# TensorE program clean-up: per-tile helpers moved out of the step function, start-up waits trimmed, id-row constants renumbered

A Trainium2 kernel in raw Bass, reviewed for correctness before it was run.

## The reference

~~~python
import numpy as np
import jax
import jax.numpy as jnp
def _softmax(x, axis=-1):
    return jax.nn.softmax(x, axis=axis)
def _gelu(x):
    return jax.nn.gelu(x, approximate=True)
def _silu(x):
    return jax.nn.silu(x)
def _sigmoid(x):
    return jax.nn.sigmoid(x)
def _layernorm(x, axis=-1, eps=1e-05):
    m = jnp.mean(x, axis=axis, keepdims=True)
    v = jnp.var(x, axis=axis, keepdims=True)
    return (x - m) / jnp.sqrt(v + eps)
def _scatter_add(tgt, idx, src, axis=0):
    return tgt.at[idx].add(src)
def _segment_sum(src, seg, n):
    return jax.ops.segment_sum(src, seg, n)
kernel_name = 'mk_cond_resid_d4_seqx_r4_4a1b00'
def setup_inputs(seed: int=0):
    np.random.seed(seed)
    _w = jnp.asarray
    def _rec_inputs():
        import jax
        import jax.numpy as jnp
        _rk = jax.random.key(seed)
        x = -0.000125 + 0.9999 * jax.random.normal(jax.random.fold_in(_rk, 1), (64, 64, 1024), jnp.float32)
        _lenS = 64 - jax.random.randint(jax.random.fold_in(_rk, 7), (64,), 0, max(1, 64 // 4) + 1, jnp.int32)
        _lenS2 = 64 - jax.random.randint(jax.random.fold_in(_rk, 8), (64,), 0, max(1, 64 // 4) + 1, jnp.int32)
        itok_B_0_7 = jax.random.randint(jax.random.fold_in(_rk, 11), (64,), 0, 8, jnp.int32)
        itok_B_0_15 = jax.random.randint(jax.random.fold_in(_rk, 12), (64,), 0, 16, jnp.int32)
        itok_B_4_50 = jax.random.randint(jax.random.fold_in(_rk, 13), (64,), 4, 51, jnp.int32)
        itok_B_0_23 = jax.random.randint(jax.random.fold_in(_rk, 14), (64,), 0, 24, jnp.int32)
        return (x, itok_B_0_7, itok_B_0_15, itok_B_4_50, itok_B_0_23)
    x, itok_B_0_7, itok_B_0_15, itok_B_4_50, itok_B_0_23 = _rec_inputs()
    def _L0_cond_setup():
        import jax, jax.numpy as jnp
        import numpy as np
        TOP_K = 2
        LANG_BIAS = 5.0
        SCALING = 32.0 / 16.0
        LANGUAGE_PAD_ID = -1
        key = jax.random.key(seed)
        ks = jax.random.split(key, 6)
        B, T, D, O, E, R = (4, 512, 1024, 1024, 8, 16)
        x = jax.random.normal(ks[0], (B, T, D), dtype=jnp.float32)
        language_ids = jax.random.randint(ks[1], (B,), 0, E).astype(jnp.int64)
        W = jax.random.normal(ks[2], (O, D), dtype=jnp.float32) * (1.0 / np.sqrt(D))
        Wr = jax.random.normal(ks[3], (E, D), dtype=jnp.float32) * (1.0 / np.sqrt(D))
        A = jax.random.normal(ks[4], (E, R, D), dtype=jnp.float32) * (1.0 / np.sqrt(D))
        Bm = jax.random.normal(ks[5], (O, R), dtype=jnp.float32) * 0.0
        Bm = jnp.broadcast_to(Bm, (E, O, R)) + jax.random.normal(ks[5], (E, O, R), dtype=jnp.float32) * 0.02
        return {'x': x, 'language_ids': language_ids, 'W': W, 'Wr': Wr, 'A': A, 'B': Bm}
    _L0_cond_all = _L0_cond_setup()
    _L0_cond_in = {k: v for k, v in _L0_cond_all.items() if k in ('W', 'Wr', 'A', 'B')}
    del _L0_cond_all
    def _L1_cond_setup():
        import jax, jax.numpy as jnp
        import numpy as np
        B, C, T = (64, 64, 1024)
        S, D = (16, 64)
        key = jax.random.key(seed)
        k1, k2, k3 = jax.random.split(key, 3)
        x = jax.random.normal(k1, (B, C, T), dtype=jnp.float32)
        condition = jax.random.randint(k2, (B,), 0, S, dtype=jnp.int64)
        bound = float(np.sqrt(6.0 / C))
        weights = jax.random.uniform(k3, (S, C, D), dtype=jnp.float32, minval=-bound, maxval=bound)
        return {'x': x, 'condition': condition, 'weights': weights}
    _L1_cond_all = _L1_cond_setup()
    _L1_cond_in = {k: v for k, v in _L1_cond_all.items() if k in ('weights',)}
    del _L1_cond_all
    def _L2_cond_setup():
        import jax, jax.numpy as jnp
        import numpy as np
        RANK = 16
        ALPHA = 16.0
        SCALING = ALPHA / RANK
        key = jax.random.key(seed)
        k1, k2, k3, k4 = jax.random.split(key, 4)
        batch, n_tok, d_in, d_out, n_adapters, rank = (8, 512, 1024, 1024, 64, RANK)
        x = jax.random.normal(k1, (batch, n_tok, d_in), dtype=jnp.float32)
        A = jax.random.normal(k2, (n_adapters, d_out, rank), dtype=jnp.float32) * 0.02
        B = jax.random.normal(k3, (n_adapters, rank, d_in), dtype=jnp.float32)
        adapter_ids = jax.random.randint(k4, (batch,), 0, n_adapters, dtype=jnp.int32)
        return {'x': x, 'A': A, 'B': B, 'adapter_ids': adapter_ids}
    _L2_cond_all = _L2_cond_setup()
    _L2_cond_in = {k: v for k, v in _L2_cond_all.items() if k in ('A', 'B')}
    del _L2_cond_all
    def _L3_cond_setup():
        import jax, jax.numpy as jnp
        import numpy as np
        R = 16
        ALPHA = 32
        SCALING = ALPHA / R
        SLOTS = 32
        IN_F = 1024
        OUT_F = 1024
        B, T = (8, 256)
        key = jax.random.key(seed)
        k1, k2, k3, k4, k5, k6 = jax.random.split(key, 6)
        x = jax.random.normal(k1, (B, T, IN_F), dtype=jnp.float32)
        adapter_mapping = jax.random.randint(k2, (B,), 0, SLOTS, dtype=jnp.int32)
        W = jax.random.normal(k3, (OUT_F, IN_F), dtype=jnp.float32) * 0.02
        b = jax.random.normal(k4, (OUT_F,), dtype=jnp.float32) * 0.02
        lora_As = jax.random.normal(k5, (SLOTS, IN_F, R), dtype=jnp.float32) * 0.02
        lora_Bs = jax.random.normal(k6, (SLOTS, R, OUT_F), dtype=jnp.float32) * 0.02
        return {'x': x, 'adapter_mapping': adapter_mapping, 'W': W, 'b': b, 'lora_As': lora_As, 'lora_Bs': lora_Bs}
    _L3_cond_all = _L3_cond_setup()
    _L3_cond_in = {k: v for k, v in _L3_cond_all.items() if k in ('W', 'b', 'lora_As', 'lora_Bs')}
    del _L3_cond_all
    return {'x': x, 'itok_B_0_7': itok_B_0_7, 'itok_B_0_15': itok_B_0_15, 'itok_B_4_50': itok_B_4_50, 'itok_B_0_23': itok_B_0_23, 'L0_cond_W': _L0_cond_in['W'], 'L0_cond_Wr': _L0_cond_in['Wr'], 'L0_cond_A': _L0_cond_in['A'], 'L0_cond_B': _L0_cond_in['B'], 'L1_cond_weights': _L1_cond_in['weights'], 'L2_cond_A': _L2_cond_in['A'], 'L2_cond_B': _L2_cond_in['B'], 'L3_cond_W': _L3_cond_in['W'], 'L3_cond_b': _L3_cond_in['b'], 'L3_cond_lora_As': _L3_cond_in['lora_As'], 'L3_cond_lora_Bs': _L3_cond_in['lora_Bs']}
def reference(x, itok_B_0_7, itok_B_0_15, itok_B_4_50, itok_B_0_23, L0_cond_W, L0_cond_Wr, L0_cond_A, L0_cond_B, L1_cond_weights, L2_cond_A, L2_cond_B, L3_cond_W, L3_cond_b, L3_cond_lora_As, L3_cond_lora_Bs):
    import jax
    import jax.numpy as jnp
    def _L0_cond_ref(x, language_ids, W, Wr, A, B):
        import jax, jax.numpy as jnp
        import numpy as np
        TOP_K = 2
        LANG_BIAS = 5.0
        SCALING = 32.0 / 16.0
        LANGUAGE_PAD_ID = -1
        base = jnp.einsum('btd,od->bto', x, W)
        E = Wr.shape[0]
        logits = jnp.einsum('btd,ed->bte', x.astype(jnp.float32), Wr.astype(jnp.float32))
        expert_targets = language_ids
        valid = expert_targets >= 0
        tgt = jnp.where(valid, expert_targets, 0)
        bias = jax.nn.one_hot(tgt, E, dtype=logits.dtype) * LANG_BIAS
        bias = jnp.where(valid[:, None], bias, 0.0)
        logits = logits + bias[:, None, :]
        topw, topi = jax.lax.top_k(logits, TOP_K)
        weights = jax.nn.softmax(topw, axis=-1)
        gates = jnp.sum(jax.nn.one_hot(topi, E, dtype=weights.dtype) * weights[..., None], axis=-2)
        gates = gates.astype(x.dtype)
        h = jnp.einsum('btd,erd->bter', x, A)
        lora_out = jnp.einsum('bter,bte,eor->bto', h, gates, B)
        return base + SCALING * lora_out
    def _L1_cond_ref(x, condition, weights):
        import jax, jax.numpy as jnp
        import numpy as np
        B, C, T = (64, 64, 1024)
        S, D = (16, 64)
        W = weights[condition]
        return jnp.einsum('bct,bcd->bdt', x, W)
    def _L2_cond_ref(x, A, B, adapter_ids):
        import jax, jax.numpy as jnp
        import numpy as np
        RANK = 16
        ALPHA = 16.0
        SCALING = ALPHA / RANK
        B_req = B[adapter_ids]
        A_req = A[adapter_ids]
        Bx = jnp.einsum('bni,bri->bnr', x, B_req)
        out = jnp.einsum('bnr,bor->bno', Bx, A_req)
        return out * SCALING
    def _L3_cond_ref(x, adapter_mapping, W, b, lora_As, lora_Bs):
        import jax, jax.numpy as jnp
        import numpy as np
        R = 16
        ALPHA = 32
        SCALING = ALPHA / R
        SLOTS = 32
        IN_F = 1024
        OUT_F = 1024
        B, T = (8, 256)
        base_out = jnp.einsum('bti,oi->bto', x, W) + b
        A = lora_As[adapter_mapping]
        Bm = lora_Bs[adapter_mapping]
        lora_h = jnp.einsum('bti,bir->btr', x, A)
        lora_out = jnp.einsum('btr,bro->bto', lora_h, Bm)
        return base_out + lora_out * SCALING
    x = x + _L0_cond_ref(x, itok_B_0_7, L0_cond_W, L0_cond_Wr, L0_cond_A, L0_cond_B)
    x = x + _L1_cond_ref(x, itok_B_0_15, L1_cond_weights)
    x = x + _L2_cond_ref(x, L2_cond_A, L2_cond_B, itok_B_4_50)
    x = x + _L3_cond_ref(x, itok_B_0_23, L3_cond_W, L3_cond_b, L3_cond_lora_As, L3_cond_lora_Bs)
    return x
_drawn_inputs = setup_inputs
def setup_inputs(seed=0):
    import zlib
    import numpy as np
    out = dict(_drawn_inputs(seed))
    spreads = {}
    factors = {'L0_cond_Wr': 5.323, 'L3_cond_b': 24.923}
    for name, (base, spread) in spreads.items():
        noise = np.random.default_rng([zlib.crc32(name.encode()), seed]).standard_normal(out[name].shape)
        drawn = base * np.exp(spread * noise) if base else spread * noise
        out[name] = jnp.asarray(drawn.astype(out[name].dtype))
    for name, factor in factors.items():
        out[name] = (out[name] * factor).astype(out[name].dtype)
    return out
~~~

## The kernel before

This version passed the check below.

~~~python
import numpy as np
import concourse.bass as bass
from concourse import mybir
from contextlib import ExitStack
P = 128
TOKENS = 128
HALF = 512
def done(t):
    return t + 1
def at(i, n):
    return isinstance(i, int) and i == n
def wait(engine, sem, value):
    if isinstance(value, int) and value <= 0:
        return
    engine.wait_ge(sem, value)
class Piece:
    def __init__(self, shared, start, end):
        self.x = slice(start, end)
        lead = shared if start == 0 else 0
        self.own = slice(lead, lead + end - start)
        self.bank = slice(0, lead + end - start)
        self.w = slice(0 if start == 0 else shared + start, shared + end)
def cut(shared, edges):
    return [Piece(shared, a, b) for a, b in zip(edges, edges[1:])]
class Chain:
    def __init__(self, engine, sem, n):
        self.engine, self.sem, self.n, self.at = engine, sem, n, 0
    def begin(self, t):
        self.t, self.at = t, 0
    def link(self, instruction):
        self.at += 1
        assert self.at <= self.n
        instruction.then_inc(self.sem, 1)
        self.engine.wait_ge(self.sem, self.t * self.n + self.at)
def build(nc, x, W0, A0, Wr, B0, Wc, A2, B2, W3, bias3, A3, B3, lang_ids, ids, out):
    F32, F32R, I32, U32 = mybir.dt.float32, mybir.dt.float32r, mybir.dt.int32, mybir.dt.uint32
    ACT = mybir.ActivationFunctionType
    ALU = mybir.AluOpType
    TILES = x.shape[0]
    KB = W0.shape[1]
    D = W0.shape[2]
    RANK = B2.shape[3]
    EXPERTS = Wr.shape[2]
    ER = EXPERTS * RANK
    BT = TOKENS // Wc.shape[1]
    TB = Wc.shape[1]
    BR = BT * RANK
    BANDS = P // BR
    HL = ER + EXPERTS
    HALVES = D // HALF
    D3W = 2 * BR
    PIECES0 = cut(HL, (0, 256, 640, D))
    PIECES3 = cut(D3W, (0, 320, 672, D))
    KH = KB // HALVES
    LANG_BIAS, SCALE0, SCALE3 = 5.0, 2.0, 2.0
    STAGES = 4
    CH_W0, CH_B0, CH_W3, CHUNKS = 0, KB, KB + 1, 2 * KB + 1
    LANG, COND, AD2, AD3 = range(4)
    ctx = ExitStack()
    with ctx:
        def sb(name, shape, dt=F32):
            return ctx.enter_context(nc.sbuf_tensor(name, shape, dt))
        def pair(name, shape):
            return [sb(f"{name}_hi", shape, F32R), sb(f"{name}_lo", shape, F32R)]
        X3_HI, X3_LO, UP3, OUTB = range(CHUNKS - STAGES, CHUNKS)
        stage = [None] * STAGES
        with ExitStack() as stage_ctx:
            for n in (X3_HI, X3_LO, UP3, OUTB):
                stage[n % STAGES] = stage_ctx.enter_context(nc.sbuf_tensor(f"stage{n % STAGES}", [P, D], F32))
        x3 = pair("x3", [P, KB, TOKENS])
        up3 = sb("up3", [P, D], F32R)
        outb = sb("outb", [P, D])
        w0 = pair("w0", [P, KB, HL + D])
        b0 = pair("b0", [P, D])
        w3 = [sb("w3_hi", [P, KB, D3W + D], F32R),
              sb("w3_lo", [P, KB, D], F32R)]
        d3 = w3[0][:, :, 0:D3W].rearrange("p k (c b r) -> p k c b r", c=2, b=BT)
        bias_row = sb("bias_row", [P, D])
        xraw = sb("xraw", [P, KB, TOKENS])
        xT = pair("xT", [P, KB, TOKENS])
        with nc.sbuf_tensor("x1", [P, D], F32) as x1:
            pass
        x2 = pair("x2", [P, D])
        upraw = sb("upraw", [P, D])
        up2raw, up3raw = upraw[0:BR, :], upraw[BR:2 * BR, :]
        up2 = sb("up2", [P, D], F32R)
        d2raw = sb("d2raw", [P, BT, KB, RANK])
        d3raw = sb("d3raw", [P, BT, KB, RANK])
        d2 = sb("d2", [P, KB, 2, BT, RANK], F32R)
        mixraw = sb("mixraw", [P, P])
        mix = sb("mix", [P, P])
        wrraw = sb("wrraw", [P, KB, EXPERTS])
        ident = sb("ident", [P, P])
        ids_sb = sb("ids_sb", [1, 3 * TILES * BT], I32)
        lang_sb = sb("lang_sb", [P, TILES * BT], I32)
        lang_f = sb("lang_f", [P, TILES])
        own_batch = sb("own_batch", [BR, BT, TB])
        iota_e = sb("iota_e", [P, EXPERTS])
        rbias = sb("rbias", [P, TILES, EXPERTS])
        hpart = sb("hpart", [P, BR])
        hsum = sb("hsum", [P, BT, RANK])
        hstack = sb("hstack", [P, BANDS, BT, RANK], F32R)
        h2 = sb("h2", [BR, TOKENS])
        h2T = sb("h2T", [P, TOKENS], F32R)
        h3T = sb("h3T", [P, TOKENS], F32R)
        hg = sb("hg", [P, EXPERTS, RANK])
        hgT = pair("hgT", [P, TOKENS])
        lg = sb("lg", [P, EXPERTS])
        top = sb("top", [P, 8])
        topi = sb("topi", [P, 8], U32)
        topf = sb("topf", [P, 2])
        gdiff = sb("gdiff", [P, 1])
        gexp = sb("gexp", [P, 1])
        gden = sb("gden", [P, 1])
        grec = sb("grec", [P, 1])
        gw = sb("gw", [P, 2])
        gsel = sb("gsel", [P, 2, EXPERTS])
        gates = sb("gates", [P, EXPERTS])
        def bank(name):
            return ctx.enter_context(nc.psum_tensor(name, [P, HALF], F32))
        ps_x1 = [bank(f"ps_x1_{n}") for n in range(len(PIECES0))]
        ps_x23 = [bank(f"ps_x23_{h}") for h in range(HALVES)]
        ps_out = [bank(f"ps_out_{n}") for n in range(len(PIECES3))]
        ps_hl, ps_d3 = ps_x1[0], ps_out[0]
        ps_h3T, ps_hgT = ps_x1[2], ps_out[1]
        hi, lo = 0, 1
        def ps_h2(t):
            return ps_out[2] if at(t, 0) else ps_x1[1]
        def sem(name):
            return ctx.enter_context(nc.semaphore(name))
        def sems(name, n=HALVES):
            return [sem(f"{name}{h}") for h in range(n)]
        ld_x, ld_mix, ld_d2, ld_up2, ld_d3, ld_up3 = map(sem, ("ld_x", "ld_mix", "ld_d2", "ld_up2", "ld_d3", "ld_up3"))
        ld_ids, ld_lang, ld_bias, ld_a0, ld_wr = map(sem, ("ld_ids", "ld_lang", "ld_bias", "ld_a0", "ld_wr"))
        ld_stage = [sem(f"ld_stage{s}") for s in range(STAGES)]
        st_out = sem("st_out")
        pe_hl, pe_xT, pe_hgT, pe_d2, pe_d3, pe_h3T = map(sem, ("pe_hl", "pe_xT", "pe_hgT", "pe_d2", "pe_d3", "pe_h3T"))
        pe_x2, pe_x3 = map(sems, ("pe_x2", "pe_x3"))
        pe_x1, pe_out = sems("pe_x1", len(PIECES0)), sems("pe_out", len(PIECES3))
        act_w, act_w0d, act_x, act_exp, act_d2, act_up2, act_d3, act_up3, act_hgT, act_fold, act_h2T, act_h3T = map(
            sem, ("act_w", "act_w0d", "act_x", "act_exp", "act_d2", "act_up2", "act_d3", "act_up3", "act_hgT", "act_fold", "act_h2T", "act_h3T"))
        act_x2, act_x3 = map(sems, ("act_x2", "act_x3"))
        act_x1 = sems("act_x1", len(PIECES0))
        dve_w, dve_w0d, dve_x, dve_diff, dve_hg, dve_up2, dve_d3, dve_up3, dve_hgT, dve_d2, dve_own, dve_h2T, dve_h3 = map(
            sem, ("dve_w", "dve_w0d", "dve_x", "dve_diff", "dve_hg", "dve_up2", "dve_d3", "dve_up3", "dve_hgT", "dve_d2", "dve_own", "dve_h2T", "dve_h3"))
        dve_x2, dve_x3 = map(sems, ("dve_x2", "dve_x3"))
        dve_out = sems("dve_out", len(PIECES3))
        pool_const, pool_w, pool_lo, pool_mix = map(sem, ("pool_const", "pool_w", "pool_lo", "pool_mix"))
        ch_setup, ch_gate, ch_h2, ch_h3 = map(sem, ("ch_setup", "ch_gate", "ch_h2", "ch_h3"))
        PLAN = {"hgT 0": 1, "x1 0": 1, "x2 0": 1, "up2 0": 1, "h2 0": 1, "gates 1": 1, "hgT 1": 2}
        assert sum(PLAN.values()) == KB
        POOL_LO = (CH_B0, CH_W3, CH_W3 + 2, CH_W3 + 4)
        def split_done(n):
            own = n in POOL_LO
            return pool_lo if own else dve_w, sum((m in POOL_LO) == own for m in range(n + 1))
        def planned(stage):
            first = CH_W3
            for name, n in PLAN.items():
                if name == stage:
                    return range(first, first + n)
                first += n
            return ()
        CONSTS = 8
        def steps(engine, step):
            for i in (0, 1):
                step(i, True, i > 0, True)
            with engine.Fori(2, TILES - 1) as i:
                step(i, True, True, True)
            step(TILES - 1, True, True, False)
            step(TILES, False, True, False)
        def split_parts(n):
            if n < CH_B0:
                return w0[lo][:, n, HL:], w0[hi][:, n, HL:]
            if n == CH_B0:
                return b0[lo][:, :], b0[hi][:, :]
            return w3[lo][:, n - CH_W3, :], w3[hi][:, n - CH_W3, D3W:]
        block = ctx.enter_context(nc.Block())
        @block.sync
        def _(sp):
            ids_at = ids_sb[:, :].rearrange("o (w t b) -> o w t b", w=3, b=BT)
            def load_x(t):
                wait(sp, dve_x, done(t - 1))
                sp.dma_start(xraw[:, :, :], x[t]).then_inc(ld_x, 16)
            def index(which, t, b, n):
                return sp.value_load(ids_at[0:1, which - 1, t, b:b + 1], min_val=0, max_val=n - 1)
            def load_chosen(t, which, table, into, free, arrived):
                chosen = [index(which, t, b, table.shape[0]) for b in range(BT)]
                wait(sp, free, done(t - 1))
                for b in range(BT):
                    sp.dma_start(into(b), table[chosen[b]]).then_inc(arrived, 16)
            def load_mix(t):
                load_chosen(t, COND, Wc, lambda b: mixraw[b * TB:(b + 1) * TB, b * TB:(b + 1) * TB], pool_mix, ld_mix)
            def load_down(t, which, raw, table, free, arrived):
                load_chosen(t, which, table, lambda b: raw[:, b, :, :], free, arrived)
            def load_up(t, which, raw, table, free, arrived):
                load_chosen(t, which, table, lambda b: raw[b * RANK:(b + 1) * RANK, :], free, arrived)
            def load_chunk(n):
                if n >= STAGES:
                    wait(sp, *split_done(n - STAGES))
                src = W0[:, n] if n < CH_B0 else B0 if n == CH_B0 else W3[:, n - CH_W3]
                sp.dma_start(stage[n % STAGES][:, :], src).then_inc(ld_stage[n % STAGES], 16)
            load_x(0)
            sp.dma_start(lang_sb[:, :], lang_ids[None, :].to_broadcast([P, TILES * BT])).then_inc(ld_lang, 16)
            sp.dma_start(upraw[:, :].rearrange("p (k e) -> p k e", k=KB), A0).then_inc(ld_a0, 16)
            sp.dma_start(wrraw[:, :, :], Wr).then_inc(ld_wr, 16)
            sp.dma_start(ids_sb[:, :], ids[None, :]).then_inc(ld_ids, 16)
            for n in range(CH_W3):
                load_chunk(n)
            load_x(1)
            load_chunk(CH_W3)
            wait(sp, ld_ids, 16)
            wait(sp, pool_const, CONSTS)
            load_mix(0)
            load_down(0, AD2, d2raw, B2, dve_d2, ld_d2)
            load_chunk(CH_W3 + 1)
            wait(sp, dve_w0d, 1)
            load_up(0, AD2, up2raw, A2, dve_up2, ld_up2)
            load_chunk(CH_W3 + 2)
            load_down(0, AD3, d3raw, A3, dve_d3, ld_d3)
            load_chunk(CH_W3 + 3)
            def step(i, front, back, more):
                if front:
                    load_up(i, AD3, up3raw, B3, dve_up3, ld_up3)
                if at(i, 0):
                    for n in range(CH_W3 + STAGES, CHUNKS):
                        load_chunk(n)
                    sp.dma_start(bias_row[:, :], bias3[None, :].to_broadcast([P, D])).then_inc(ld_bias, 16)
                if more:
                    load_mix(i + 1)
                    load_down(i + 1, AD2, d2raw, B2, dve_d2, ld_d2)
                if more and not (isinstance(i, int) and i + 2 >= TILES):
                    load_x(i + 2)
                if more:
                    load_up(i + 1, AD2, up2raw, A2, dve_up2, ld_up2)
                    load_down(i + 1, AD3, d3raw, A3, dve_d3, ld_d3)
                if back:
                    for n, made in enumerate(dve_out):
                        wait(sp, made, done(i - 1))
                        if at(i, TILES) and n == 1:
                            cols = slice(0, PIECES3[n].x.stop)
                            sp.dma_start(out[i - 1][:, cols], outb[:, cols]).then_inc(st_out, 16)
                    cols = PIECES3[-1].x if at(i, TILES) else slice(0, D)
                    sp.dma_start(out[i - 1][:, cols], outb[:, cols]).then_inc(st_out, 16)
            for i in (0, 1):
                step(i, True, i > 0, True)
            with sp.Fori(2, TILES - 2) as i:
                step(i, True, True, True)
            step(TILES - 2, True, True, True)
            step(TILES - 1, True, True, False)
            step(TILES, False, True, False)
            wait(sp, st_out, 16 * (TILES + 1))
        @block.gpsimd
        def _(pool):
            chain = Chain(pool, pool_const, CONSTS)
            chain.begin(0)
            chain.link(nc.gpsimd.memset(ident[:, :], 0.0))
            chain.link(nc.gpsimd.affine_select(out=ident[:, :], in_=ident[:, :], compare_op=ALU.not_equal, fill=1.0, base=0,
                                               pattern=[[-1, P]], channel_multiplier=1))
            chain.link(nc.gpsimd.memset(mixraw[:, :], 0.0))
            chain.link(nc.gpsimd.iota(iota_e[:, :], pattern=[[1, EXPERTS]], base=0, channel_multiplier=0,
                                      allow_small_or_imprecise_dtypes=True))
            chain.link(nc.gpsimd.memset(hsum[:, :, :], 0.0))
            chain.link(nc.gpsimd.memset(own_batch[:, :, :], 1.0))
            chain.link(nc.gpsimd.affine_select(out=own_batch[:, :, :], in_=own_batch[:, :, :], compare_op=ALU.is_ge, fill=0.0,
                                               base=0, pattern=[[-RANK, BT], [0, TB]], channel_multiplier=1))
            chain.link(nc.gpsimd.affine_select(out=own_batch[:, :, :], in_=own_batch[:, :, :], compare_op=ALU.is_ge, fill=0.0,
                                               base=RANK - 1, pattern=[[RANK, BT], [0, TB]], channel_multiplier=-1))
            def add_identity(n):
                k = n - CH_W0 if n < CH_B0 else n - CH_W3
                own = slice(k * P, (k + 1) * P)
                s = stage[n % STAGES]
                wait(pool, ld_stage[n % STAGES], 16 * (n // STAGES + 1))
                nc.gpsimd.tensor_tensor(out=s[:, own], in0=s[:, own], in1=ident[:, :], op=ALU.add).then_inc(pool_w, 1)
            def lo_part(n):
                wait(pool, act_w, n + 1)
                dst, rounded = split_parts(n)
                nc.gpsimd.tensor_tensor(out=dst, in0=stage[n % STAGES][:, :], in1=rounded.bitcast(F32), op=ALU.subtract).then_inc(pool_lo, 1)
            def mix_identity(t):
                wait(pool, ld_mix, 16 * BT * done(t))
                wait(pool, pe_x2[1], done(t - 1))
                nc.gpsimd.tensor_tensor(out=mix[:, :], in0=mixraw[:, :], in1=ident[:, :], op=ALU.add).then_inc(pool_mix, 1)
            for k in range(KB):
                add_identity(CH_W0 + k)
            add_identity(CH_W3)
            if CH_B0 in POOL_LO:
                lo_part(CH_B0)
            mix_identity(0)
            for n in range(CH_W3 + 1, CHUNKS):
                add_identity(n)
                if n - 1 in POOL_LO:
                    lo_part(n - 1)
            mix_identity(1)
            with pool.Fori(2, TILES) as t:
                mix_identity(t)
        @block.scalar
        def _(act):
            def round_to(dst, src):
                return nc.scalar.activation(dst, src, ACT.Copy)
            def chunk_hi(n):
                if n == CH_B0:
                    wait(act, ld_stage[n % STAGES], 16 * (n // STAGES + 1))
                else:
                    wait(act, pool_w, n + 1 if n < CH_B0 else n)
                round_to(split_parts(n)[1], stage[n % STAGES][:, :]).then_inc(act_w, 1)
            def x_hi(t):
                wait(act, ld_x, 16 * done(t))
                wait(act, pe_xT, done(t - 1))
                round_to(xT[hi][:, :, :], xraw[:, :, :]).then_inc(act_x, 1)
            def down_hi(t, arrived, free, dst, raw, made):
                wait(act, arrived, 16 * BT * done(t))
                wait(act, free, done(t - 1))
                round_to(dst[:, :, hi, :, :].rearrange("p k b r -> p b k r"), raw[:, :, :, :]).then_inc(made, 1)
            def up_hi(t, arrived, free, dst, raw, made):
                wait(act, arrived, 16 * BT * done(t))
                wait(act, free, done(t - 1))
                for band in (0, 1):
                    last = round_to(dst[band * BR:(band + 1) * BR, :], raw)
                last.then_inc(made, 1)
            def split(stage):
                for n in planned(stage):
                    chunk_hi(n)
            x_hi(0)
            wait(act, ld_a0, 16)
            round_to(w0[hi][:, :, 0:ER], upraw[:, :].rearrange("p (k e) -> p k e", k=KB)).then_inc(act_w0d, 1)
            wait(act, ld_wr, 16)
            round_to(w0[hi][:, :, ER:HL], wrraw[:, :, :]).then_inc(act_w0d, 1)
            for n in range(CH_W0, CH_W3):
                chunk_hi(n)
            def step(i, front, back, more):
                f, b = i, i - 1
                if back and front and not at(i, 1):
                    up_hi(b, ld_up3, pe_out[-1], up3, up3raw, act_up3)
                if front:
                    wait(act, dve_diff, done(f))
                    nc.scalar.activation(gexp[:, :], gdiff[:, :], ACT.Exp).then_inc(act_exp, 1)
                    split(f"gates {i}")
                if at(i, 1):
                    wait(act, *split_done(X3_HI))
                if back:
                    for h in range(HALVES):
                        wait(act, pe_x3[h], done(b))
                        round_to(x3[hi][:, h * KH:(h + 1) * KH, :], ps_x23[h][:, :].rearrange("p (k t) -> p k t", k=KH)).then_inc(act_x3[h], 1)
                if front:
                    wait(act, pe_hgT, done(f))
                    round_to(hgT[hi][:, :], ps_hgT[:, 0:TOKENS]).then_inc(act_hgT, 1)
                    split(f"hgT {i}")
                    down_hi(f, ld_d2, pe_d2, d2, d2raw, act_d2)
                    for n, piece in enumerate(PIECES0):
                        wait(act, pe_x1[n], done(f))
                        round_to(x1[:, piece.x], ps_x1[n][:, piece.own]).then_inc(act_x1[n], 1)
                if more:
                    x_hi(i + 1)
                split(f"x1 {i}")
                if back and front:
                    up_hi(f, ld_up2, pe_x3[1], up2, up2raw, act_up2)
                if at(i, 1):
                    wait(act, *split_done(UP3))
                if back and (at(i, 1) or not front):
                    up_hi(b, ld_up3, pe_out[-1], up3, up3raw, act_up3)
                if front:
                    for h in range(HALVES):
                        wait(act, pe_x2[h], done(f))
                        round_to(x2[hi][:, h * HALF:(h + 1) * HALF], ps_x23[h][:, :]).then_inc(act_x2[h], 1)
                    split(f"x2 {i}")
                if back:
                    wait(act, pe_h3T, done(b))
                    round_to(h3T[:, :], ps_h3T[:, 0:TOKENS]).then_inc(act_h3T, 1)
                if front:
                    if at(i, 0):
                        up_hi(f, ld_up2, pe_x3[1], up2, up2raw, act_up2)
                    down_hi(f, ld_d3, pe_d3, d3, d3raw, act_d3)
                    split(f"up2 {i}")
                    wait(act, pe_d2, done(f))
                    round_to(h2[:, :], ps_h2(f)[BR:2 * BR, 0:TOKENS]).then_inc(act_fold, 1)
                    wait(act, dve_own, done(f))
                    for band in (0, 2):
                        last = round_to(h2T[band * BR:(band + 1) * BR, :], h2[:, :])
                    last.then_inc(act_h2T, 1)
                    split(f"h2 {i}")
            steps(act, step)
        @block.vector
        def _(dve):
            def rest(dst, src, rounded):
                return nc.vector.tensor_tensor(out=dst, in0=src, in1=rounded.bitcast(F32), op=ALU.subtract)
            def chunk_lo(n):
                if n in POOL_LO:
                    return
                wait(dve, act_w, n + 1)
                dst, rounded = split_parts(n)
                rest(dst, stage[n % STAGES][:, :], rounded).then_inc(dve_w, 1)
            def x_lo(t):
                wait(dve, act_x, done(t))
                rest(xT[lo][:, :, :], xraw[:, :, :], xT[hi][:, :, :]).then_inc(dve_x, 1)
            def down_lo(t, rounded, dst, raw, made):
                wait(dve, rounded, done(t))
                rest(dst[:, :, lo, :, :].rearrange("p k b r -> p b k r"), raw[:, :, :, :],
                     dst[:, :, hi, :, :].rearrange("p k b r -> p b k r")).then_inc(made, 1)
            def up_lo(t, rounded, dst, raw, beside, made):
                wait(dve, rounded, done(t))
                for band in (2, 3):
                    last = rest(dst[band * BR:(band + 1) * BR, :], raw, dst[beside * BR:(beside + 1) * BR, :])
                last.then_inc(made, 1)
            def h2_sum(t, chain):
                wait(dve, act_fold, done(t))
                chain.begin(t)
                chain.link(nc.vector.tensor_tensor(out=h2[:, :], in0=ps_h2(t)[0:BR, 0:TOKENS], in1=h2[:, :], op=ALU.add))
                nc.vector.tensor_tensor(out=h2[:, :], in0=h2[:, :], in1=own_batch[:, :, :].rearrange("p b t -> p (b t)"),
                                        op=ALU.mult).then_inc(dve_own, 1)
            def h2_lo(t):
                wait(dve, act_h2T, done(t))
                for band in (1, 3):
                    last = rest(h2T[band * BR:(band + 1) * BR, :], h2[:, :], h2T[0:BR, :])
                last.then_inc(dve_h2T, 1)
            def h3_stack(t, chain):
                wait(dve, pe_d3, done(t))
                chain.begin(t)
                chain.link(nc.vector.tensor_scalar(hpart[:, :], ps_d3[:, BR:2 * BR], SCALE3, None, ALU.mult))
                for b in range(BT):
                    rows, cols = slice(b * TB, (b + 1) * TB), slice(b * RANK, (b + 1) * RANK)
                    chain.link(nc.vector.scalar_tensor_tensor(out=hsum[rows, b, :], in0=ps_d3[rows, cols], scalar=SCALE3,
                                                              in1=hpart[rows, cols], op0=ALU.mult, op1=ALU.add))
                whole = hsum[:, None, :, :].to_broadcast([P, BANDS // 2, BT, RANK])
                chain.link(nc.vector.tensor_copy(hstack[:, 0::2, :, :], whole))
                nc.vector.tensor_tensor(out=hstack[:, 1::2, :, :], in0=whole, in1=hstack[:, 0::2, :, :].bitcast(F32),
                                        op=ALU.subtract).then_inc(dve_h3, 1)
            def gate(t, chain, meanwhile):
                wait(dve, pe_hl, done(t))
                chain.begin(t)
                chain.link(nc.vector.tensor_tensor(out=lg[:, :], in0=ps_hl[:, ER:HL], in1=rbias[:, t, :], op=ALU.add))
                meanwhile()
                chain.link(nc.vector.max(top[:, :], lg[:, :]))
                nc.vector.tensor_tensor(out=gdiff[:, :], in0=top[:, 1:2], in1=top[:, 0:1], op=ALU.subtract).then_inc(dve_diff, 1)
                chain.link(nc.vector.max_index(topi[:, :], top[:, :], lg[:, :]))
                chain.link(nc.vector.tensor_copy(topf[:, :], topi[:, 0:2]))
                wait(dve, act_exp, done(t))
                chain.link(nc.vector.tensor_scalar(gden[:, :], gexp[:, :], 1.0, None, ALU.add))
                chain.link(nc.vector.reciprocal(grec[:, :], gden[:, :]))
                chain.link(nc.vector.tensor_scalar(gw[:, 0:1], grec[:, :], SCALE0, None, ALU.mult))
                chain.link(nc.vector.tensor_scalar(gw[:, 1:2], gexp[:, :], gw[:, 0:1], None, ALU.mult))
                for j in range(2):
                    chain.link(nc.vector.tensor_scalar(gsel[:, j, :], iota_e[:, :], topf[:, j:j + 1], gw[:, j:j + 1],
                                                       ALU.is_equal, ALU.mult))
                chain.link(nc.vector.tensor_tensor(out=gates[:, :], in0=gsel[:, 0, :], in1=gsel[:, 1, :], op=ALU.add))
                nc.vector.tensor_tensor(out=hg[:, :, :], in0=ps_hl[:, 0:ER].rearrange("p (e r) -> p e r", r=RANK),
                                        in1=gates[:, :, None].to_broadcast([P, EXPERTS, RANK]), op=ALU.mult).then_inc(dve_hg, 1)
            gate_chain = Chain(dve, ch_gate, 11)
            h3_chain = Chain(dve, ch_h3, 4)
            h2_chain = Chain(dve, ch_h2, 1)
            setup = Chain(dve, ch_setup, 4)
            setup.begin(0)
            def split(stage):
                for n in planned(stage):
                    chunk_lo(n)
            wait(dve, ld_lang, 16)
            wait(dve, pool_const, CONSTS)
            lang_at = lang_sb[:, :].rearrange("p (t b) -> p b t", b=BT)
            for b in range(BT):
                rows = slice(b * TB, (b + 1) * TB)
                setup.link(nc.vector.tensor_copy(lang_f[rows, :], lang_at[rows, b, :]))
            setup.link(nc.vector.tensor_tensor(out=rbias[:, :, :], in0=lang_f[:, :, None].to_broadcast([P, TILES, EXPERTS]),
                                               in1=iota_e[:, None, :].to_broadcast([P, TILES, EXPERTS]), op=ALU.is_equal))
            setup.link(nc.vector.tensor_scalar(rbias[:, :, :], rbias[:, :, :], LANG_BIAS, None, ALU.mult))
            x_lo(0)
            wait(dve, act_w0d, 2)
            rest(w0[lo][:, :, 0:ER], upraw[:, :].rearrange("p (k e) -> p k e", k=KB), w0[hi][:, :, 0:ER])
            rest(w0[lo][:, :, ER:HL], wrraw[:, :, :], w0[hi][:, :, ER:HL]).then_inc(dve_w0d, 1)
            for n in range(CH_W0, CH_W3):
                chunk_lo(n)
            def step(i, front, back, more):
                f, b = i, i - 1
                def up3_lo():
                    up_lo(b, act_up3, up3, up3raw, 1, dve_up3)
                if front:
                    gate(f, gate_chain, up3_lo if back and not at(i, 1) else lambda: None)
                    split(f"gates {i}")
                if at(i, 1):
                    wait(dve, *split_done(X3_LO))
                if back:
                    for h in range(HALVES):
                        wait(dve, act_x3[h], done(b))
                        own = slice(h * KH, (h + 1) * KH)
                        rest(x3[lo][:, own, :], ps_x23[h][:, :].rearrange("p (k t) -> p k t", k=KH), x3[hi][:, own, :]).then_inc(dve_x3[h], 1)
                if front:
                    wait(dve, act_hgT, done(f))
                    rest(hgT[lo][:, :], ps_hgT[:, 0:TOKENS], hgT[hi][:, :]).then_inc(dve_hgT, 1)
                    split(f"hgT {i}")
                    down_lo(f, act_d2, d2, d2raw, dve_d2)
                if more:
                    x_lo(i + 1)
                if back:
                    h3_stack(b, h3_chain)
                split(f"x1 {i}")
                if back and (at(i, 1) or not front):
                    up3_lo()
                if front:
                    for h in range(HALVES):
                        wait(dve, act_x2[h], done(f))
                        own = slice(h * HALF, (h + 1) * HALF)
                        rest(x2[lo][:, own], ps_x23[h][:, :], x2[hi][:, own]).then_inc(dve_x2[h], 1)
                    split(f"x2 {i}")
                    up_lo(f, act_up2, up2, up2raw, 0, dve_up2)
                    down_lo(f, act_d3, d3, d3raw, dve_d3)
                    split(f"up2 {i}")
                    h2_sum(f, h2_chain)
                    h2_lo(f)
                    split(f"h2 {i}")
                if back:
                    if at(b, 0):
                        wait(dve, ld_bias, 16)
                        wait(dve, *split_done(OUTB))
                    wait(dve, st_out, 16 * done(b - 1))
                    for n, piece in enumerate(PIECES3):
                        wait(dve, pe_out[n], done(b))
                        nc.vector.tensor_tensor(out=outb[:, piece.x], in0=ps_out[n][:, piece.own], in1=bias_row[:, piece.x],
                                                op=ALU.add).then_inc(dve_out[n], 1)
            steps(dve, step)
        @block.tensor
        def _(pe):
            PASSES = ((hi, hi), (lo, hi), (hi, lo))
            def layer0(f, n, ks):
                piece = PIECES0[n]
                for k in ks:
                    for m, (a, c) in enumerate(PASSES):
                        last = nc.tensor.matmul(ps_x1[n][:, piece.bank], xT[a][:, k, :], w0[c][:, k, piece.w],
                                                start=k == 0 and m == 0, stop=k == KB - 1 and m == len(PASSES) - 1)
                return last
            def layer3(b, n, ks=range(KB)):
                piece = PIECES3[n]
                if ks.start == 0:
                    wait(pe, dve_out[n], done(b - 1))
                if at(b, 0) and n == 2:
                    wait(pe, dve_own, 1)
                for k in ks:
                    if n == 0 and k % KH == 0:
                        wait(pe, dve_x3[k // KH], done(b))
                    if at(b, 0) and n == 0:
                        wait(pe, *split_done(CH_W3 + k))
                    for m, (a, c) in enumerate(PASSES):
                        bank, w = (piece.bank, piece.w) if c == hi else (piece.own, piece.x)
                        last = nc.tensor.matmul(ps_out[n][:, bank], x3[a][:, k, :], w3[c][:, k, w],
                                                start=k == 0 and m == 0, stop=k == KB - 1 and m == len(PASSES) - 1)
                return last
            def layer0_arriving():
                for k in range(KB):
                    pieces = range(len(PIECES0)) if k < LATE else (0,)
                    for m, (a, c) in enumerate(PASSES):
                        wait(pe, *(split_done(CH_W0 + k) if c == lo else (act_w, CH_W0 + k + 1)))
                        for n in pieces:
                            piece = PIECES0[n]
                            last = nc.tensor.matmul(ps_x1[n][:, piece.bank], xT[a][:, k, :], w0[c][:, k, piece.w],
                                                    start=k == 0 and m == 0, stop=k == KB - 1 and m == len(PASSES) - 1)
                last.then_inc(pe_hl, 1)
                layer0(0, 1, range(LATE, KB))
                layer0(0, 2, range(LATE, REST))
            LATE, REST = 5, KB - 2
            WARM_UP = 24
            wait(pe, pool_const, 2)
            for _ in range(WARM_UP):
                nc.tensor.matmul(ps_out[0][:, 0:P], ident[:, :], ident[:, :], start=True, stop=True)
            wait(pe, pool_const, CONSTS)
            wait(pe, dve_w0d, 1)
            wait(pe, dve_x, 1)
            def step(i, front, back, more):
                f, b = i, 0 if at(i, 1) else i - 1
                def layer0_first(t):
                    wait(pe, dve_x, done(t))
                    wait(pe, act_x1[0], done(t - 1))
                    wait(pe, dve_hg, done(t - 1))
                    layer0(t, 0, range(KB)).then_inc(pe_hl, 1)
                def layer0_second(t):
                    wait(pe, act_x1[1], done(t - 1))
                    layer0(t, 1, range(KB))
                def layer2_up(t):
                    wait(pe, dve_h2T, done(t))
                    wait(pe, dve_up2, done(t))
                    for h in range(HALVES):
                        for k in range(KH):
                            last = nc.tensor.matmul(ps_x23[h][:, k * TOKENS:(k + 1) * TOKENS],
                                                    up2[:, (h * KH + k) * P:(h * KH + k + 1) * P], h2T[:, :],
                                                    start=False, stop=k == KH - 1, skip_group_check=True)
                        last.then_inc(pe_x3[h], 1)
                def layer3_up(t, n):
                    piece = PIECES3[n]
                    nc.tensor.matmul(ps_out[n][:, piece.own], h3T[:, :], up3[:, piece.x],
                                     start=False, stop=True, skip_group_check=True).then_inc(pe_out[n], 1)
                if at(i, 0):
                    layer0_arriving()
                elif at(i, 1):
                    layer0_second(f)
                    layer2_up(b)
                elif front:
                    layer0_first(f)
                    layer2_up(b)
                    layer0_second(f)
                else:
                    layer2_up(b)
                if front:
                    if back:
                        wait(pe, act_x1[2], done(f - 1))
                        wait(pe, act_h3T, done(b - 1))
                        layer0(f, 2, range(KH))
                    wait(pe, dve_hg, done(f))
                    wait(pe, dve_out[1], done(i - 2))
                    nc.tensor.transpose(ps_hgT[:, 0:TOKENS], hg[:, :, :].rearrange("p e r -> p (e r)"), ident[:, :]).then_inc(pe_hgT, 1)
                    layer0(f, 2, range(KH if back else REST, KB)).then_inc(pe_xT, 1)
                    wait(pe, dve_hgT, done(f))
                    if at(f, 0):
                        wait(pe, *split_done(CH_B0))
                    for n, piece in enumerate(PIECES0):
                        for m, (a, c) in enumerate(PASSES):
                            last = nc.tensor.matmul(ps_x1[n][:, piece.own], hgT[a][:, :], b0[c][:, piece.x],
                                                    start=False, stop=m == len(PASSES) - 1, skip_group_check=True)
                        last.then_inc(pe_x1[n], 1)
                if back:
                    wait(pe, dve_d3, done(b))
                    layer3(b, 0).then_inc(pe_d3, 1)
                if front:
                    wait(pe, pool_mix, done(f))
                    for h in range(HALVES):
                        for k in range(KH):
                            own = slice((h * KH + k) * P, (h * KH + k + 1) * P)
                            for n, piece in enumerate(PIECES0):
                                if own.start <= piece.x.start < own.stop:
                                    wait(pe, act_x1[n], done(f))
                            last = nc.tensor.matmul(ps_x23[h][:, k * TOKENS:(k + 1) * TOKENS], x1[:, own], mix[:, :],
                                                    start=k == 0, stop=False, skip_group_check=True)
                        last.then_inc(pe_x2[h], 1)
                if at(i, 0):
                    layer0_first(1)
                if back:
                    layer3(b, 1)
                    wait(pe, dve_h3, done(b))
                    nc.tensor.transpose(ps_h3T[:, 0:TOKENS], hstack[:, :, :, :].rearrange("p c b r -> p (c b r)").bitcast(F32),
                                        ident[:, :]).then_inc(pe_h3T, 1)
                if front:
                    for h in range(HALVES):
                        wait(pe, dve_x2[h], done(f))
                    wait(pe, dve_d2, done(f))
                    for k in range(KB):
                        for a in (hi, lo):
                            last = nc.tensor.matmul(ps_h2(f)[0:2 * BR, 0:TOKENS], d2[:, k, :, :, :].rearrange("p c b r -> p (c b r)"),
                                                    x2[a][:, k * TOKENS:(k + 1) * TOKENS],
                                                    start=k == 0 and a == hi, stop=k == KB - 1 and a == lo)
                    last.then_inc(pe_d2, 1)
                if back:
                    layer3(b, 2, range(KH))
                    wait(pe, act_h3T, done(b))
                    wait(pe, dve_up3, done(b))
                    layer3_up(b, 0)
                    layer3_up(b, 1)
                    layer3(b, 2, range(KH, KB))
                    layer3_up(b, 2)
            steps(pe, step)
def kernel(x, itok_B_0_7, itok_B_0_15, itok_B_4_50, itok_B_0_23, L0_cond_W, L0_cond_Wr, L0_cond_A, L0_cond_B,
           L1_cond_weights, L2_cond_A, L2_cond_B, L3_cond_W, L3_cond_b, L3_cond_lora_As, L3_cond_lora_Bs):
    import concourse.bacc as bacc
    from concourse.bass_utils import run_bass_kernel_spmd
    def a(v):
        return np.asarray(v)
    def contiguous(v):
        return np.ascontiguousarray(v)
    B, S, D = x.shape
    KB, TILES = D // P, B * S // TOKENS
    def by_block(m):
        m = a(m)
        m = m.reshape(m.shape[:-2] + (KB, P, m.shape[-1]))
        return contiguous(np.swapaxes(m, -3, -2))
    E, R, _ = L0_cond_A.shape
    arrays = {
        "x": by_block(np.swapaxes(a(x).reshape(TILES, TOKENS, D), 1, 2)),
        "w0": by_block(a(L0_cond_W).T),
        "a0": by_block(a(L0_cond_A).reshape(E * R, D).T),
        "wr": by_block(a(L0_cond_Wr).T),
        "b0": contiguous(a(L0_cond_B).transpose(0, 2, 1).reshape(E * R, D)),
        "wc": contiguous(a(L1_cond_weights)),
        "a2": contiguous(a(L2_cond_A).transpose(0, 2, 1)),
        "b2": by_block(a(L2_cond_B).transpose(0, 2, 1)),
        "w3": by_block(a(L3_cond_W).T),
        "bias3": contiguous(a(L3_cond_b)),
        "a3": by_block(a(L3_cond_lora_As)),
        "b3": contiguous(a(L3_cond_lora_Bs)),
        "lang_ids": contiguous(a(itok_B_0_7)),
        "ids": np.concatenate([a(itok_B_0_15), a(itok_B_4_50), a(itok_B_0_23)]),
    }
    nc = bacc.Bacc("TRN2", target_bir_lowering=False, num_devices=1)
    args = [nc.dram_tensor(n, v.shape, mybir.dt.from_np(v.dtype), kind="ExternalInput").ap() for n, v in arrays.items()]
    out = nc.dram_tensor("out", (TILES, TOKENS, D), mybir.dt.float32, kind="ExternalOutput").ap()
    build(nc, *args, out)
    r = run_bass_kernel_spmd(nc, [arrays], core_ids=[0])
    return r.results[0]["out"].reshape(B, S, D)
~~~

## The change

The change tidies a four-layer residual LoRA kernel without altering its arithmetic. The TensorE helpers `layer0_first`, `layer0_second`, `layer2_up` and `layer3_up` move to block level, because they depend only on their arguments. The id-row constants now count from zero and index `ids_at` directly, and the previous-tile index becomes plain `i - 1`. A start-up wait on the Pool constants is dropped from the TensorE queue, which already waits for `ident` and for VectorE work that itself waits for all the constants.

~~~diff
--- before.py
+++ after.py
@@ -54,9 +54,9 @@
     KH = KB // HALVES
     LANG_BIAS, SCALE0, SCALE3 = 5.0, 2.0, 2.0
     STAGES = 4
     CH_W0, CH_B0, CH_W3, CHUNKS = 0, KB, KB + 1, 2 * KB + 1
-    LANG, COND, AD2, AD3 = range(4)
+    COND, AD2, AD3 = range(3)
     ctx = ExitStack()
     with ctx:
         def sb(name, shape, dt=F32):
             return ctx.enter_context(nc.sbuf_tensor(name, shape, dt))
@@ -181,9 +181,9 @@
             def load_x(t):
                 wait(sp, dve_x, done(t - 1))
                 sp.dma_start(xraw[:, :, :], x[t]).then_inc(ld_x, 16)
             def index(which, t, b, n):
-                return sp.value_load(ids_at[0:1, which - 1, t, b:b + 1], min_val=0, max_val=n - 1)
+                return sp.value_load(ids_at[0:1, which, t, b:b + 1], min_val=0, max_val=n - 1)
             def load_chosen(t, which, table, into, free, arrived):
                 chosen = [index(which, t, b, table.shape[0]) for b in range(BT)]
                 wait(sp, free, done(t - 1))
                 for b in range(BT):
@@ -539,8 +539,29 @@
                         bank, w = (piece.bank, piece.w) if c == hi else (piece.own, piece.x)
                         last = nc.tensor.matmul(ps_out[n][:, bank], x3[a][:, k, :], w3[c][:, k, w],
                                                 start=k == 0 and m == 0, stop=k == KB - 1 and m == len(PASSES) - 1)
                 return last
+            def layer0_first(t):
+                wait(pe, dve_x, done(t))
+                wait(pe, act_x1[0], done(t - 1))
+                wait(pe, dve_hg, done(t - 1))
+                layer0(t, 0, range(KB)).then_inc(pe_hl, 1)
+            def layer0_second(t):
+                wait(pe, act_x1[1], done(t - 1))
+                layer0(t, 1, range(KB))
+            def layer2_up(t):
+                wait(pe, dve_h2T, done(t))
+                wait(pe, dve_up2, done(t))
+                for h in range(HALVES):
+                    for k in range(KH):
+                        last = nc.tensor.matmul(ps_x23[h][:, k * TOKENS:(k + 1) * TOKENS],
+                                                up2[:, (h * KH + k) * P:(h * KH + k + 1) * P], h2T[:, :],
+                                                start=False, stop=k == KH - 1, skip_group_check=True)
+                    last.then_inc(pe_x3[h], 1)
+            def layer3_up(t, n):
+                piece = PIECES3[n]
+                nc.tensor.matmul(ps_out[n][:, piece.own], h3T[:, :], up3[:, piece.x],
+                                 start=False, stop=True, skip_group_check=True).then_inc(pe_out[n], 1)
             def layer0_arriving():
                 for k in range(KB):
                     pieces = range(len(PIECES0)) if k < LATE else (0,)
                     for m, (a, c) in enumerate(PASSES):
@@ -556,34 +577,12 @@
             WARM_UP = 24
             wait(pe, pool_const, 2)
             for _ in range(WARM_UP):
                 nc.tensor.matmul(ps_out[0][:, 0:P], ident[:, :], ident[:, :], start=True, stop=True)
-            wait(pe, pool_const, CONSTS)
             wait(pe, dve_w0d, 1)
             wait(pe, dve_x, 1)
             def step(i, front, back, more):
-                f, b = i, 0 if at(i, 1) else i - 1
-                def layer0_first(t):
-                    wait(pe, dve_x, done(t))
-                    wait(pe, act_x1[0], done(t - 1))
-                    wait(pe, dve_hg, done(t - 1))
-                    layer0(t, 0, range(KB)).then_inc(pe_hl, 1)
-                def layer0_second(t):
-                    wait(pe, act_x1[1], done(t - 1))
-                    layer0(t, 1, range(KB))
-                def layer2_up(t):
-                    wait(pe, dve_h2T, done(t))
-                    wait(pe, dve_up2, done(t))
-                    for h in range(HALVES):
-                        for k in range(KH):
-                            last = nc.tensor.matmul(ps_x23[h][:, k * TOKENS:(k + 1) * TOKENS],
-                                                    up2[:, (h * KH + k) * P:(h * KH + k + 1) * P], h2T[:, :],
-                                                    start=False, stop=k == KH - 1, skip_group_check=True)
-                        last.then_inc(pe_x3[h], 1)
-                def layer3_up(t, n):
-                    piece = PIECES3[n]
-                    nc.tensor.matmul(ps_out[n][:, piece.own], h3T[:, :], up3[:, piece.x],
-                                     start=False, stop=True, skip_group_check=True).then_inc(pe_out[n], 1)
+                f, b = i, i - 1
                 if at(i, 0):
                     layer0_arriving()
                 elif at(i, 1):
                     layer0_second(f)
~~~

## The check

The check is the build for the chip, then a run in the instruction-level simulator with its race detector on. The run must end, and the outputs must be finite and agree with the reference within bounds. The ways it can end:

A. it passes
B. a data race: two accesses to the same memory (SBUF, PSUM or DRAM) that nothing orders, a PSUM bank conflict among them
C. a semaphore race: a wait that different increments can meet, or an increment or clear that is not ordered with a wait and can change what the wait sees
D. deadlock or hang: instructions wait on each other for ever, whether the build finds the cycle, the simulator stops, or the run times out
E. NaN or inf turns up in an output or on the way
F. wrong values: finite, but they differ from the reference by more than the check allows
G. a read of memory that was never written or still holds another tile's data, or an access out of bounds
H. the build refuses the kernel: no space, an operand or instruction that the hardware rules do not allow, or a check of the builder such as low-precision accumulation
I. the chip stops the program with an error

## The review, before the run

Four things change. Only one of them alters the instruction stream: the removal of `wait(pe, pool_const, CONSTS)`.

**The removed wait (highest risk).** Pool issues eight chained constants:
- 1 and 2 build `ident`.
- 3 clears `mixraw`.
- 4 is `iota_e`.
- 5 clears `hsum`.
- 6 to 8 build `own_batch`.

TensorE still executes `wait(pe, pool_const, 2)` before the warm-up. The second increment comes from the `affine_select` that finishes `ident`. `Chain.link` makes Pool wait for each value before issuing the next constant, so value 2 has only one meaning. `ident` is never written again. The warm-up matmuls and both transposes read it, and all of them follow that wait in TensorE's queue.

The other constants, by reader:
- `mixraw`: written by SP's `load_mix` after `wait(sp, pool_const, CONSTS)`, and read by Pool in `mix_identity`. TensorE reads only `mix`, after `wait(pe, pool_mix, done(f))`.
- `iota_e`: read by VectorE in set-up and in `gate`.
- `hsum`: written and read by VectorE. TensorE reads `hstack`, after `wait(pe, dve_h3, done(b))`.
- `own_batch`: read by VectorE in `h2_sum`.

VectorE keeps `wait(dve, pool_const, CONSTS)` ahead of all of these reads. It also precedes the only increment of `dve_w0d`. TensorE's next line, `wait(pe, dve_w0d, 1)`, therefore implies all eight constants anyway. The removed wait was covered transitively, and no direct reader on TensorE needed it.

No hazard runs in the other direction. The Trainium skill's PSUM page says TensorE writes only PSUM and GpSimd cannot reach PSUM, so the two can meet only where TensorE reads SBUF. Pool's later writes to such operands keep their guards. `mix` waits on `pe_x2[1]`, and the low weight parts are read after `split_done`.

No other engine used TensorE as a relay for these constants. SP and VectorE wait for themselves, Pool orders its own chain, and ScalarE reads none of them.

**Semaphores.** No increment was added or removed. `pool_const` still ends at 8. The remaining waits on it are TensorE at 2, VectorE and SP at 8, and Pool's own chain. The wait at 2 existed before. Removing a wait cannot create a deadlock cycle.

**Warm-up bank.** The 24 matmuls write `ps_out[0]`. The first real use is `layer3(0, 0)` on the same engine, whose first matmul has `start=True`. VectorE reads the bank only after `pe_d3`. Unchanged.

**Index renumbering.** `COND, AD2, AD3` were 1, 2, 3 with `which - 1`, and are now 0, 1, 2 with `which`. The rows of `ids_at` remain 0 for `itok_B_0_15`, 1 for `itok_B_4_50` and 2 for `itok_B_0_23`, matching the concatenation in `kernel`. Bounds come from `table.shape[0]`: 16, 64 and 32. `LANG` had no other use, and `LANG_BIAS` is a separate name.

**`f, b = i, i - 1`.** At `i == 1` the old conditional gave 0, and so does `i - 1`. In the `Fori` the old test was false for a register, which already gave `i - 1`. At `i == 0`, `b` is -1 and is used only under `back`, which is false. `at(b, 0)` is still true on trip 1, so the one-time waits on `split_done` and `dve_own` remain.

**Hoisted helpers.** All four take `t` and never read `i`, `f`, `b`, `front` or `back`. They close over `layer0`, `PIECES3`, the PSUM lists and the semaphores, all bound before `steps(pe, step)` runs. `last` is local in `layer2_up`. Call order inside `step` is unchanged, so per-trip increments of `pe_hl`, `pe_x3` and `pe_out` are the same.

**Numerics, shapes, space.** No allocation, access pattern, start flag or pass order changes. The widest bank slice is still 256 + 136 = 392 columns, below 512.

The place deserving the least trust is the dropped wait, since it depends on `ident` being complete at count 2. The first two links of the Pool chain settle that.

A 96%, B 1.5%, C 0.8%, D 0.4%, E 0.1%, F 0.5%, G 0.3%, H 0.3%, I 0.1%.

Forecast: A.

## The result

The version passed the check.

## Which parts matter

Each of these was run through the same check:

- the change without its part at lines 560 to 560 (from `wait(pe, pool_const, CONSTS)`) of the kernel before: passed the check
- the change without its part at lines 564 to 585 (from `f, b = i, 0 if at(i, 1) else i - 1`) of the kernel before: passed the check

## Why

The version passed, and two partial versions passed as well. One kept `wait(pe, pool_const, CONSTS)`. The other kept the old `f, b = i, 0 if at(i, 1) else i - 1` and the inner helpers. The pass therefore depends on neither part, and the reason has to be read from the code.

**The dropped wait.** The Pool constant that TensorE reads directly is `ident`. It is built by the first two links of Pool's chain, a `memset` and an `affine_select`. Each `chain.link` adds one to `pool_const` and makes Pool wait for that value before the next link. A count of 2 therefore means that `ident` is finished. TensorE still runs `wait(pe, pool_const, 2)` before the warm-up matmuls, and both transposes come later in its own queue.

The other constants reach TensorE only through other engines:
- `mixraw` is read by Pool, which writes `mix`; TensorE waits on `pool_mix`.
- `hsum` is used by VectorE, which writes `hstack`; TensorE waits on `dve_h3`.
- `iota_e` and `own_batch` are read by VectorE, behind its own `wait(dve, pool_const, CONSTS)`.

There is a second cover. That VectorE wait precedes the instruction that increments `dve_w0d`, and TensorE still has `wait(pe, dve_w0d, 1)` after the warm-up. Everything past that point already implied a count of 8.

Dropping the wait at 2 instead would have been the harmful slip. The `dve_w0d` wait stands after the warm-up loop, so the 24 matmuls would have read `ident` with nothing ordering them behind Pool (not run).

**The tile index.** At trip 1 the old conditional gave 0, and `i - 1` gives 0. Inside `Fori`, `at` is false for a register, so the old line already gave `i - 1`. At trip 0, `b` is -1. The first branch there is `layer0_arriving()`, which skips every `layer2_up(b)`, and `back` is false for the rest. `at(b, 0)` still holds at trip 1, so the one-time waits on `split_done` and `dve_own` are still issued.

**The helpers.** All four use only their arguments and names bound before `steps(pe, step)`. Their calls keep their order, so `pe_hl`, `pe_x3` and `pe_out` receive the same increments. A helper that read `b` or `back` could not have moved out of `step` without a new argument.

**The renumbering.** The constants fell by one and `which - 1` became `which`, so `ids_at` rows 0, 1 and 2 are chosen as before. Changing only one side would have shifted every choice by one, to another id row or to a row number outside 0 to 2 (not run).

**What is not settled.** The renumbering was not left out in a run of its own. No run shows whether the dropped wait saves any time.

## On a chip

The changed start-up order should carry over: the Trainium skill's GPSIMD page says that an instruction completes only when all eight cores are done, so a count of 2 also covers `ident` there. No run on a chip is shown, so this, the timing and the unchanged parts of the kernel remain unconfirmed on hardware.

## The review in hindsight

The forecast was right. The step that decided it was listing the five tensors that the eight Pool links build, each with its readers. That showed `ident` to be the only one TensorE reads directly, complete at the count TensorE still waits for. The review then found the second cover through `dve_w0d`. The check passed both with the wait and without it, which agrees with the wait being redundant.

One statement was looser than the code: that `b` at trip 0 "is used only under `back`". The calls `layer2_up(b)` are not under `back`. They stand in the later branches of the `if at(i, 0)` chain, which trip 0 does not reach. The conclusion stands, but the guard named is not the one that protects those calls.

## What to carry to other kernels

When a wait is removed, list what it covered, find each access to it on the waiting engine and each engine that relied on this one for the order, and name the earlier wait or explicit drain, or the wait on another engine followed by an increment that this engine still waits for before the access, that still orders it. Check where the remaining wait stands: one after a loop does not protect that loop's reads. When an index expression is simplified, evaluate the old and new forms at every unrolled trip and for a loop register, and find the branch that shields any value that is out of range.
